# A change to a kernel

A Trainium2 kernel in raw Bass. Each change is traced through the code before it is run; then its result is given, and at the end why.

## The inputs

From the reference program:

~~~python
kernel_name = 'mk_early_fusion_d2_tok_img1024_r4_8a9f63'
~~~

The reference program's inputs, by name, type and shape:

~~~text
x: float32 [32, 3, 96, 96]
txt: float32 [32, 32, 256]
L0_tok_W: float32 [256, 768]
L0_tok_b: float32 [256]
L0_attn_Wq: float32 [256, 256]
L0_attn_bq: float32 [256]
L0_attn_Wk: float32 [256, 256]
L0_attn_bk: float32 [256]
L0_attn_Wv: float32 [256, 256]
L0_attn_bv: float32 [256]
L0_attn_Wo: float32 [256, 256]
L0_attn_bo: float32 [256]
L0_ffn_router_w: float32 [64, 256]
L0_ffn_e_bias: float32 [64]
L0_ffn_Wg: float32 [64, 256, 128]
L0_ffn_Wu: float32 [64, 256, 128]
L0_ffn_Wd: float32 [64, 128, 256]
L0_ffn_SWg: float32 [256, 256]
L0_ffn_SWu: float32 [256, 256]
L0_ffn_SWd: float32 [256, 256]
L1_attn_W_A: float32 [16, 256]
L1_attn_W_V: float32 [256, 256]
L1_attn_W_O: float32 [256, 256]
L1_attn_b_O: float32 [256]
L1_ffn_W1: float32 [8, 256, 1024]
L1_ffn_b1: float32 [8, 1024]
L1_ffn_W2: float32 [8, 1024, 256]
L1_ffn_b2: float32 [8, 256]
L1_ffn_Wr: float32 [256, 8]
L1_ffn_br: float32 [8]
~~~

## The kernel

This version passes the check below. Parts that the changes do not touch are left out, as marked.

~~~python
import concourse.bass as bass
from concourse import mybir
from contextlib import ExitStack
import numpy as np
P = 128
D = 256
DC = D // P
B = 32
NPATCH = 36
NTXT = 32
S = NPATCH + NTXT
T = B * S
NT = T // P
# ... lines 14 to 21 left out
E0, K0, I0 = 64, 8, 128
G0, KG = 8, 4
SCALE0 = 2.5
REPLACED = -3e38
E1, F1 = 8, 1024
FC1 = F1 // P
SLOTS0 = ((T * K0 + E0 * (P - 1)) // P + 7) // 8 * 8
# ... lines 29 to 31 left out
TOK0 = T // 2
EBLK = 8
ABLK = 4
# ... lines 35 to 40 left out
fp16 = mybir.dt.float16
# ... lines 42 to 47 left out
def constants():
# ... lines 49 to 56 left out
    parts = {
# ... lines 58 to 64 left out
        "group_before": np.tile((g[None, :] < g[:, None]).reshape(1, -1) * 1.0, (P, 1)),
# ... lines 66 to 82 left out
def early_fusion(nc, a, out, upto=99):
    ctx = ExitStack()
    with ctx:
        k = {}
        def sb(name, shape, dt=fp32, stack=ctx):
            return stack.enter_context(nc.sbuf_tensor(name, shape, dt))
# ... lines 89 to 105 left out
        def const(name, cols=None):
# ... lines 107 to 127 left out
def embed_and_norm(nc, a, k):
# ... lines 129 to 133 left out
    with ExitStack() as st:
        sb = lambda n, s, d=fp32: k["sb"](n, s, d, st)
# ... lines 136 to 142 left out
        ps = st.enter_context(nc.psum_tensor("emb_ps", [P, 2, 512], fp32))
# ... lines 144 to 157 left out
        with nc.Block() as block:
            @block.sync
            def _(sp):
# ... lines 161 to 173 left out
                sp.dma_start(attn["bo"][:, :], a["bo"].broadcast_to([P, D])).then_inc(attn_in, 16)
# ... lines 175 to 258 left out
            def _(dve):
                for i in range(NB):
# ... lines 261 to 275 left out
                    for t in range(lo, hi):
                        nc.vector.tensor_scalar(xn[:, t, :], h[:, t, :], mv[:, t, 0:1], rstd[:, t:t + 1],
                                                ALU.subtract, ALU.mult).then_inc(normed, 1)
def window_attention(nc, a, k, m, aT, wo):
# ... lines 280 to 284 left out
    with ExitStack() as st:
        sb = lambda n, s, d=fp32: k["sb"](f"wa_{n}", s, d, st)
# ... lines 287 to 309 left out
        def jobs(step, first, last):
            before = ("v", step) if step < ABLK else None
# ... lines 312 to 337 left out
        with nc.Block() as block:
            @block.sync
            def _(sp):
                sp.dma_start(wo[:, :, :], a["wo"]).then_inc(m["routing_in"], 16)
                sp.dma_start(m["router"][:, :, :], a["router"]).then_inc(m["routing_in"], 16)
                sp.dma_start(m["e_bias"][:, :], a["e_bias"].broadcast_to([P, E0])).then_inc(m["routing_in"], 16)
# ... lines 344 to 346 left out
            def _(pool):
# ... lines 348 to 351 left out
                def add_bias(t):
                    nc.gpsimd.tensor_tensor(h[:, t, :], h[:, t, :], bo[:, :], ALU.add).then_inc(biased, 1)
                def body(blk, table):
                    for step in range(UNITS):
# ... lines 356 to 363 left out
                        if not (isinstance(blk, int) and blk == 0 and step < 2):
                            pool.wait_ge(scored, blk * UNITS + step - 1)
                        nc.gpsimd.tensor_tensor(
                            kheads[:, step % 2, :, :],
                            kT[:, c, b * S:(b + 1) * S].unsqueeze(1).broadcast_to([P, HC, S]),
                            head_of, ALU.mult).then_inc(keys_spread, 1)
# ... lines 370 to 378 left out
            def _(pe):
# ... lines 380 to 422 left out
                def body(blk, table):
                    start = isinstance(blk, int) and blk == 0
                    for step in range(UNITS):
                        c, b = step // ABLK, step % ABLK
                        before, behind, late = table[step]
# ... lines 428 to 439 left out
                        mm.then_inc(scored, 1)
# ... lines 441 to 463 left out
            def _(dve):
                def normalise(unit, slot):
                    dve.wait_ge(weighted, unit + 1)
                    out3 = pout[0:S, 0:HC * VW].rearrange("q (m v) -> q m v", v=VW)
                    nc.vector.reciprocal(invsum[:, slot, :], out3[:, :, HD]).then_inc(inverted, 1)
                    dve.wait_ge(inverted, unit + 1)
                    nc.vector.tensor_tensor(outs[:, slot, :].rearrange("q (m v) -> q m v", v=HD), out3[:, :, 0:HD],
                                            invsum[:, slot, :].unsqueeze(2).broadcast_to([S, HC, HD]),
                                            ALU.mult).then_inc(normalised, 1)
                def body(blk, table):
                    start = isinstance(blk, int) and blk == 0
                    for step in range(UNITS):
                        unit = blk * UNITS + step
                        scores = pscore[0:S, step % 2, :, 0:4 * S].rearrange("q g (m n) -> q g m n", n=S)
                        dve.wait_ge(scored, unit + 1)
                        if not (start and step < 4):
                            dve.wait_ge(turned, unit - 3)
                        nc.vector.tensor_tensor(four(probs[:, step % 4, :, :]), scores,
                                                k["const"]("mask").unsqueeze(1).unsqueeze(1)
                                                .broadcast_to([S, 2, HC // 2, S]), ALU.add).then_inc(masked, 1)
# ... lines 484 to 487 left out
                        nc.vector.tensor_tensor(probs[:, step % 4, :, :], probs[:, step % 4, :, :],
                                                peak[:, step % 2, :].unsqueeze(2).broadcast_to([S, HC, S]),
                                                ALU.subtract).then_inc(shifted, 1)
# ... lines 491 to 496 left out
            def _(act):
                scale = float(HD) ** -0.5
# ... lines 499 to 517 left out
                def exp(unit, slot):
                    act.wait_ge(shifted, unit + 1)
                    nc.scalar.activation(probs[:, slot, :, :], probs[:, slot, :, :], ACT.Exp, scale=scale)\
                        .then_inc(exped, 1)
                def move_turned(unit, slot):
                    act.wait_ge(turned, unit + 1)
                    nc.scalar.activation(four(probsT[:, slot, :, :]),
# ... lines 525 to 532 left out
                def body(blk, table):
                    start = isinstance(blk, int) and blk == 0
                    for step in range(UNITS):
                        unit = blk * UNITS + step
                        before, behind, late = table[step]
                        if before:
                            move_job(blk, *before)
# ... lines 540 to 553 left out
                    if step < 1:
                        exp(n_units - 1, 3)
                    if step < 2:
                        move_turned(n_units + step - 2, step % 2)
def places(k, st, name, E, K, n_slots):
    sb = lambda n, s, d=fp32: k["sb"](f"{name}_{n}", s, d, st)
    return dict(
# ... lines 561 to 571 stand in the diff
        slot=sb("slot", [P, NT, K]), slot_i=sb("slot_i", [P, NT, K], i32),
        hi_i=sb("hi_i", [P, NT, K], i32), lo_i=sb("lo_i", [P, NT, K], i32),
        hi_pair=sb("hi_pair", [P, NT, K, 2], fp16), lo_pair=sb("lo_pair", [P, NT, K, 2], fp16),
        below=sb("below", [P, E]), tile_expert=sb("tile_expert", [P, 2]),
    )
def count_places_1(nc, dve, link, r, prank, ptotal, ranks_ready, totals_ready):
    vt = nc.vector.tensor_tensor
    upto = r["upto"]
    dve.wait_ge(totals_ready, 1)
    link(nc.vector.tensor_tensor_scan(upto[:, :], r["carry"][:, :], ptotal, 0.0, ALU.mult, ALU.add))
    by_expert = upto[:, :].rearrange("p (e t) -> p e t", t=NT)
    by_tile = upto[:, :].rearrange("p (e t) -> p t e", t=NT)
    link(nc.vector.tensor_scalar(r["tiles_i"][:, :], by_expert[:, :, NT - 1], float(P - 1), None, ALU.add))
    link(nc.vector.tensor_scalar(r["tiles_i"][:, :], r["tiles_i"][:, :], 7, None, ALU.arith_shift_right))
    link(nc.vector.tensor_copy(r["tiles"][:, :], r["tiles_i"][:, :]))
    link(nc.vector.tensor_tensor_scan(r["ends"][:, :], r["tiles"][:, :], r["zeros"][:, :], 0.0, ALU.add, ALU.add))
    link(vt(r["base"][:, :], r["ends"][:, :], r["tiles"][:, :], ALU.subtract))
    link(nc.vector.tensor_scalar(r["base"][:, :], r["base"][:, :], float(P), None, ALU.mult))
    dve.wait_ge(ranks_ready, 1)
    link(vt(r["rank"][:, :, :], prank.rearrange("p (t e) -> p t e", e=E1), by_tile, ALU.add))
    link(vt(r["rank"][:, :, :], r["rank"][:, :, :], r["base"][:, :].unsqueeze(1).broadcast_to([P, NT, E1]), ALU.add))
    link(vt(r["rank"][:, :, :], r["rank"][:, :, :], r["chosen"][:, :, :], ALU.mult))
    link(nc.vector.tensor_reduce(r["slot"][:, :, 0], r["rank"][:, :, :], AX.X, ALU.max))
    link(nc.vector.tensor_copy(r["slot_i"][:, :, :], r["slot"][:, :, :]))
    link(nc.vector.tensor_scalar(r["hi_i"][:, :, :], r["slot_i"][:, :, :], 7, None, ALU.arith_shift_right))
    link(nc.vector.tensor_scalar(r["lo_i"][:, :, :], r["slot_i"][:, :, :], P - 1, None, ALU.bitwise_and))
    link(nc.vector.tensor_copy(r["hi_h"][:, :], r["hi_i"][:, :, 0]))
    link(nc.vector.tensor_copy(r["lo_h"][:, :], r["lo_i"][:, :, 0]))
def one_hots_1(nc, dve, k, r, link, hot):
    vt = nc.vector.tensor_tensor
    iota = r["iota_h"]
    for lo, hi in HOT_PARTS:
        n = hi - lo
        wide = lambda x, m: x[:, lo:hi].unsqueeze(2).broadcast_to([P, n, m])
        vt(r["lo_hot"][:, lo:hi, :], iota[:, 0:P].unsqueeze(1).broadcast_to([P, n, P]), wide(r["lo_h"], P), ALU.is_equal)
        link(vt(r["hi_is"][:, lo:hi, :], iota[:, 0:SLOTS1].unsqueeze(1).broadcast_to([P, n, SLOTS1]),
                wide(r["hi_h"], SLOTS1), ALU.is_equal))
        vt(r["hi_hot"][:, lo:hi, :], r["hi_is"][:, lo:hi, :], wide(r["token_h"], SLOTS1), ALU.mult).then_inc(hot, 1)
def gather_table_1(nc, pe, r, ptable, hot, tabled):
    for part, (lo, hi) in enumerate(HOT_PARTS):
        pe.wait_ge(hot, part + 1)
        for t in range(lo, hi):
# ... lines 614 to 649 stand in the diff
    E = r["E"]
    for q in range(2):
        link(nc.vector.tensor_scalar(r["below"][:, :], r["ends"][:, :], k["const"]("slot_tile")[:, q:q + 1], None,
                                     ALU.is_le, ALU.add, accum_out=r["tile_expert"][:, q:q + 1]))
    nc.vector.tensor_scalar(r["tile_expert"][:, :], r["tile_expert"][:, :], float(E - 1), None, ALU.min)\
        .then_inc(counted, 1)
def turn_experts(nc, k, pe, r, prow, counted, row_turned):
    pe.wait_ge(counted, 1)
    for q in range(2):
        mm = nc.tensor.matmul(prow[:, q * P:(q + 1) * P], r["tile_expert"][:, q:q + 1], k["const"]("ident"),
                              start=True, stop=True)
    mm.then_inc(row_turned, 1)
def banks(ps, E):
    per = 512 // E
    for t0 in range(0, NT, per):
        n = min(per, NT - t0)
        b = t0 // per
        yield t0, n, ps[:, b, 0:n * E].rearrange("p (t e) -> p t e", e=E)
def attention_and_mixture_0(nc, a, k):
    with ExitStack() as st:
        sb = lambda n, s, d=fp32: k["sb"](f"m0_{n}", s, d, st)
        x_rows = nc.dram_tensor("m0_x_rows", (T, D), fp32).ap()
        y_rows = nc.dram_tensor("m0_y_rows", (SLOTS0 * P, D), fp32).ap()
        coef = sb("coef", [P, NT, E0])
        ids = sb("ids", [P, SLOTS0], u32)
        tile_expert_row = sb("tile_expert_row", [1, 2 * P], i32)
        r = places(k, st, "m0", E0, K0, SLOTS0)
        with ExitStack() as js:
            jb = lambda n, s, d=fp32: k["sb"](f"m0_{n}", s, d, js)
            m = dict(coef=coef, ids=ids, tile_expert_row=tile_expert_row, x_rows=x_rows,
                     router=jb("router", [P, DC, E0]), e_bias=jb("e_bias", [P, E0]),
# ... lines 681 to 687 left out
        expert_tiles_0(nc, a, k, ids, tile_expert_row, x_rows, y_rows, r, coef, wt)
        clear_sems(nc, k)
        roll_layer(nc, a, k, r, wt, y_rows)
def join_and_route(nc, k, m, r, aT, wo):
    h, xn, xT = k["h"], k["xn"], k["xT"]
    ident = k["const"]("ident")
    coef, ids, tile_expert_row, x_rows = m["coef"], m["ids"], m["tile_expert_row"], m["x_rows"]
    router, e_bias, up, down = m["router"], m["e_bias"], m["up"], m["down"]
# ... lines 696 to 701 stand in the diff
        eps, std, rstd = rb("eps", [P, 1]), rb("std", [P, NT]), rb("rstd", [P, NT])
        score = rb("score", [P, NT, E0])
        biased = rb("biased", [P, NT, E0])
        top1, low1 = rb("top1", [P, NT * G0, 4]), rb("low1", [P, NT * G0, 4])
# ... lines 706 to 712 stand in the diff
        r["hi_hot"] = rb("hi_hot", [P, HOT_BUFS, K0, SLOTS0], fp16)
        gate_act = rb("gate_act", [P, 2, D])
        up_sb = rb("up_sb", [P, 2, D])
        hid = rb("hid", [P, 2, D])
        down_sb = rb("down_sb", [P, 2, D])
        pup = rs.enter_context(nc.psum_tensor("m0_pup", [P, 2, 512], fp32))
        pdown = rs.enter_context(nc.psum_tensor("m0_pdown", [P, 2, 512], fp32))
        pcount = rs.enter_context(nc.psum_tensor("m0_pcount", [P, 3, 512], fp32))
        ptable = rs.enter_context(nc.psum_tensor("m0_ptable", [P, 512], fp32))
# ... lines 722 to 731 stand in the diff
            def _(sp):
                for t in range(NT):
                    sp.wait_ge(normed, t + 1)
                    sp.dma_start(x_rows[t * P:(t + 1) * P, :], xn[:, t, :]).then_inc(rows_out, 16)
                sp.wait_ge(rows_out, NT * 16)
# ... lines 737 to 745 stand in the diff
                    if t >= 2:
                        pool.wait_ge(down_done, t - 1)
                    nc.gpsimd.tensor_tensor(hid[:, t % 2, :], gate_act[:, t % 2, :], up_sb[:, t % 2, :],
                                            ALU.mult).then_inc(hid_ready, 1)
                    if t >= 1:
                        pool.wait_ge(down_moved, t)
                        nc.gpsimd.tensor_tensor(h[:, t - 1, :], h[:, t - 1, :], down_sb[:, (t - 1) % 2, :],
                                                ALU.add).then_inc(shared_added, 1)
                pool.wait_ge(down_moved, NT)
                nc.gpsimd.tensor_tensor(h[:, NT - 1, :], h[:, NT - 1, :], down_sb[:, (NT - 1) % 2, :],
                                        ALU.add).then_inc(shared_added, 1)
            @block.scalar
            def _(act):
                act.wait_ge(eps_set, 1)
                def score_bank(n):
                    t0, count, ap = list(banks(pcount, E0))[n]
                    act.wait_ge(logits, t0 + count)
                    nc.scalar.activation(score[:, t0:t0 + count, :], ap, ACT.Sigmoid).then_inc(scored, 1)
# ... lines 764 to 778 left out
                for t in range(NT):
                    act.wait_ge(up_done, t + 1)
                    if t >= 2:
                        act.wait_ge(hid_ready, t - 1)
                    nc.scalar.activation(gate_act[:, t % 2, :], pup[:, t % 2, 0:D], ACT.Silu)
# ... lines 784 to 791 stand in the diff
                    if t >= 2:
                        pe.wait_ge(added, t - 1)
                    for c in range(DC):
                        mm = nc.tensor.matmul(pproj[:, t % 2, 0:D], aT[:, c, t * P:(t + 1) * P], wo[:, c, :],
                                              start=(c == 0), stop=(c == DC - 1))
# ... lines 797 to 804 left out
                def route(t):
                    pe.wait_ge(turn_moved, t + 1)
                    for c in range(DC):
                        mm = nc.tensor.matmul(pcount[:, t // 8, (t % 8) * E0:(t % 8 + 1) * E0],
# ... lines 809 to 813 left out
                for i in range(NT + BEHIND):
                    if i < NT:
                        project(i)
                    for lo, hi in BATCHES:
                        if i == hi - 1 + BEHIND:
                            for t in range(lo, hi):
                                turn(t)
# ... lines 821 to 831 stand in the diff
                    if t >= 2:
                        pe.wait_ge(down_moved, t - 1)
                    for c in range(DC):
                        mm = nc.tensor.matmul(pdown[:, t % 2, 0:D], hid[:, t % 2, c * P:(c + 1) * P], down[:, c, :],
# ... lines 836 to 842 stand in the diff
                    for f in range(4):
                        for c in range(DC):
                            mm = nc.tensor.matmul(pup[:, t % 2, f * P:(f + 1) * P], up[:, c, f * P:(f + 1) * P],
                                                  xT[:, c, t * P:(t + 1) * P], start=(c == 0), stop=(c == DC - 1))
                    mm.then_inc(up_done, 1)
# ... lines 848 to 862 stand in the diff
                    dve.wait_ge(projected, t + 1)
                    nc.vector.tensor_tensor(h[:, t, :], h[:, t, :], pproj[:, t % 2, 0:D], ALU.add).then_inc(added, 1)
                def state(t):
                    dve.wait_ge(added, t + 1)
                    nc.vector.bn_stats(stats[:, t, :], h[:, t, :]).then_inc(stated, 1)
# ... lines 868 to 870 left out
                def normalise(n):
# ... lines 872 to 876 left out
                    for t in range(lo, hi):
                        nc.vector.tensor_scalar(xn[:, t, :], h[:, t, :], mv[:, t, 0:1], rstd[:, t:t + 1],
                                                ALU.subtract, ALU.mult).then_inc(normed, 1)
                for i in range(NT + 3):
                    if i < NT:
                        add(i)
# ... lines 883 to 890 left out
                def link(ins):
                    done[0] += 1
                    ins.then_inc(chain, 1)
                    dve.wait_ge(chain, done[0])
                vt = nc.vector.tensor_tensor
                dve.wait_ge(routing_in, 80)
                dve.wait_ge(scored, 3)
                link(vt(biased[:, :, :], score[:, :, :], e_bias[:, :].unsqueeze(1).broadcast_to([P, NT, E0]), ALU.add))
                b8 = biased[:, :, :].rearrange("p t (g e) -> p (t g) e", g=G0)
# ... lines 900 to 907 left out
                link(vt(low3[:, :], low2[:, :, 0], low2[:, :, 1], ALU.max))
                link(vt(low3[:, :], low3[:, :], mid3[:, :], ALU.max))
                link(vt(group[:, :, :].rearrange("p t g -> p (t g)"), top3[:, :], low3[:, :], ALU.add))
                g_in = group[:, :, :].unsqueeze(3).broadcast_to([P, NT, G0, G0])
                g_other = group[:, :, :].unsqueeze(2).broadcast_to([P, NT, G0, G0])
# ... lines 913 to 920 stand in the diff
                link(nc.vector.tensor_scalar(kept[:, :], kept[:, :], float(KG), None, ALU.is_lt))
                link(vt(b8, b8, kept[:, :].unsqueeze(2).broadcast_to([P, NT * G0, E0 // G0]), ALU.mult))
                for t in range(NT):
                    last = nc.vector.max(best8[:, t, :], biased[:, t, :])
                link(last)
# ... lines 926 to 943 stand in the diff
        u = t % HOT_BUFS
        act.wait_ge(low_found, t + 1)
        if t >= HOT_BUFS:
            act.wait_ge(hot_used, t - HOT_BUFS + 1)
        nc.scalar.activation(r["lo_hot"][:, u, :, :], r["lo_is"][:, u, :, :], ACT.Copy, scale=token[:, t:t + 1])\
            .then_inc(low_ready, 1)
def one_hots_0(nc, dve, r, low_found, low_ready, hot, hot_used):
    def hots(out, n, pair):
        by_pair = r["iota_h"][:, 0:n].rearrange("p (n two) -> p n two", two=2)
        return nc.vector.tensor_tensor(out.rearrange("p k (n two) -> p k n two", two=2),
                                       by_pair.unsqueeze(1).broadcast_to([P, K0, n // 2, 2]),
                                       pair.unsqueeze(2).broadcast_to([P, K0, n // 2, 2]), ALU.is_equal)
    for t in range(NT):
        u = t % HOT_BUFS
        if t >= HOT_BUFS:
            dve.wait_ge(low_ready, t - HOT_BUFS + 1)
        hots(r["lo_is"][:, u, :, :], P, r["lo_pair"][:, t, :, :]).then_inc(low_found, 1)
        if t >= HOT_BUFS:
            dve.wait_ge(hot_used, t - HOT_BUFS + 1)
        hots(r["hi_hot"][:, u, :, :], r["n_slots"], r["hi_pair"][:, t, :, :]).then_inc(hot, 1)
def gather_table_0(nc, pe, r, ptable, hot, low_ready, hot_used, tabled, tiles=range(NT)):
    for t in tiles:
        u = t % HOT_BUFS
        pe.wait_ge(hot, t + 1)
        pe.wait_ge(low_ready, t + 1)
        for kk in range(K0):
            mm = nc.tensor.matmul(ptable[:, 0:r["n_slots"]], r["lo_hot"][:, u, kk, :], r["hi_hot"][:, u, kk, :],
                                  start=(t == 0 and kk == 0), stop=(t == NT - 1 and kk == K0 - 1))
        mm.then_inc(tabled if t == NT - 1 else hot_used, 1)
def expert_tiles_0(nc, a, k, ids, tile_expert_row, x_rows, y_rows, r, coef, wt):
    ident = k["const"]("ident")
    R = 8
    ROUNDS = SLOTS0 // R
# ... lines 977 to 980 left out
    with ExitStack() as es:
        sb = lambda n, s, d=fp32: k["sb"](f"x0_{n}", s, d, es)
# ... lines 983 to 989 left out
        same = sb("same", [P, K0, E0])
# ... lines 991 to 994 left out
        (indexed, gathers, turned, turn_moved, up_done, gated, hid_ready, down_done, down_moved, late_in, weighed) = sems(
            nc, k, "x0", "indexed gathers turned turn_moved up_done gated hid_ready down_done down_moved late_in weighed")
# ... lines 997 to 999 left out
        with nc.Block() as block:
# ... lines 1001 to 1006 left out
            def _(sp):
                def expert_of(n, s):
                    return sp.value_load(tile_expert_row[0:1, bass.ds(s * ROUNDS + n, 1)], min_val=0, max_val=E0 - 1)
# ... lines 1010 to 1016 left out
                sp.dma_start(late["b_o"][:, :], a["b_o"].broadcast_to([P, D])).then_inc(late_in, 16)
                sp.dma_start(late["br"][:, :], a["br"].broadcast_to([P, E1])).then_inc(late_in, 16)
# ... lines 1019 to 1026 left out
            def _(pool):
                def take_ids(n, s):
                    nc.gpsimd.tensor_copy(idx[:, s:s + 1], ids[:, bass.ds(s * ROUNDS + n, 1)]).then_inc(indexed, 1)
# ... lines 1030 to 1045 left out
            def _(pe):
# ... lines 1047 to 1053 left out
                def up(j, s, rnd, early):
# ... lines 1055 to 1063 left out
                    mm.then_inc(up_done, 1)
# ... lines 1065 to 1082 left out
            def _(act):
                def move_turned(first, j, s):
                    act.wait_ge(turned, j + 1)
                    if not first:
                        act.wait_ge(up_done, j - R + 1)
                    nc.scalar.activation(xt[:, s, :], pturn[:, s % 2, 0:D], ACT.Copy).then_inc(turn_moved, 1)
                def silu(early, j, s):
                    act.wait_ge(up_done, j + 1)
# ... lines 1091 to 1130 left out
                def link(ins):
                    done[0] += 1
                    ins.then_inc(weighed, 1)
                    dve.wait_ge(weighed, done[0])
# ... lines 1135 to 1139 left out
                        ins = nc.vector.tensor_tensor(same[:, :, :], r["rank"][:, t, :].unsqueeze(1).broadcast_to([P, K0, E0]),
                                                      r["slot8"][:, t, :].unsqueeze(2).broadcast_to([P, K0, E0]),
                                                      ALU.is_equal)
# ... lines 1143 to 1179 left out
def roll_layer(nc, a, k, r, wt, y_rows):
# ... lines 1181 to 1210 left out
    with ExitStack() as st:
        sb = lambda n, s, d=fp32: k["sb"](f"rl_{n}", s, d, st)
# ... lines 1213 to 1226 left out
        pz = st.enter_context(nc.psum_tensor("rl_pz", [P, 512], fp32))
# ... lines 1228 to 1233 left out
        (indexed, set_up, added, in_measured, out_measured, logged, rooted, scaled, normed, turned, turn_moved, z_done, z_moved,
         z_shifted, exped, z_normed, z_turned, zt_moved, zf_done, zf_moved, v_done, v_moved, forwarded, terms, multiplied,
         inverted, out_moved, projected, proj_added, logits, rows_out, chain, biased) = sems(
# ... lines 1237 to 1242 left out
        with nc.Block() as block:
# ... lines 1244 to 1257 left out
            def _(pool):
                nc.gpsimd.tensor_copy(idx[:, :], r["slot"][:, :, :].rearrange("p t k -> p (t k)")).then_inc(indexed, 1)
                nc.gpsimd.memset(eps[:, :], EPS).then_inc(set_up, 1)
                pool.wait_ge(indexed, 1)
                def add_bias(t):
                    pool.wait_ge(normed, turn_at["in", t] + 1)
                    nc.gpsimd.tensor_tensor(h[:, t, :], h[:, t, :], late["b_o"][:, :], ALU.add).then_inc(biased, 1)
# ... lines 1265 to 1278 left out
            def _(pe):
# ... lines 1280 to 1287 left out
                def mix_logits(g):
# ... lines 1289 to 1291 left out
                    for c in range(DC):
                        mm = nc.tensor.matmul(pz[0:H, 0:GC], late["w_a"][:, c, :], xT[:, c, g * GC:(g + 1) * GC],
# ... lines 1294 to 1312 left out
                def turn_mix(g):
                    pe.wait_ge(z_normed, g + 1)
                    for b in range(GI):
                        mm = nc.tensor.transpose(pz[0:S, b * H:(b + 1) * H], z[:, b, :], ident[0:H, 0:H])
                    mm.then_inc(z_turned, 1)
                def forward_mix(g):
                    pe.wait_ge(zt_moved, g + 1)
                    for part in range(2):
                        mm = nc.tensor.matmul(pz[0:NF, (1 + part) * GI * H:(2 + part) * GI * H], fwd[part],
# ... lines 1322 to 1340 left out
                        for c in range(DC):
                            mm = nc.tensor.matmul(pr[:, s, :], aT[:, c, t * P:(t + 1) * P], late["w_o"][:, c, :],
                                                  start=(c == 0), stop=(c == DC - 1))
                    mm.then_inc(projected, 1)
                def fill(g, n):
# ... lines 1346 to 1358 stand in the diff
                    for c in range(DC):
                        mm = nc.tensor.matmul(plog[:, t * E1:(t + 1) * E1], x4[:, t % 3, c * P:(c + 1) * P],
                                              late["wr"][:, c, :], start=(c == 0), stop=(c == DC - 1))
                    mm.then_inc(logits, 1)
                for i in range(STEPS):
                    g1, g2, g3 = i - 1, i - 2, i - 3
                    has1, has2 = 0 <= g1 < NG, 0 <= g2 < NG
# ... lines 1366 to 1399 left out
            def _(act):
# ... lines 1401 to 1405 left out
                def move_mix(g):
# ... lines 1407 to 1409 left out
                    nc.scalar.activation(z[:, :, :].rearrange("m b s -> m (b s)"), pz[0:H, 0:GC], ACT.Copy,
                                         scale=float(HD) ** -0.5).then_inc(z_moved, 1)
# ... lines 1412 to 1451 left out
                act.wait_ge(set_up, 1)
# ... lines 1453 to 1483 left out
            def _(dve):
                done = [0]
                def link(ins):
                    done[0] += 1
                    ins.then_inc(chain, 1)
                    dve.wait_ge(chain, done[0])
                def combine(t):
                    dve.wait_ge(y_in[t % YR], (t // YR + 1) * K0 * 16)
                    for kk in range(K0):
                        if kk:
                            dve.wait_ge(added, t * K0 + kk)
                        nc.vector.scalar_tensor_tensor(h[:, t, :], y[:, t % YR, kk, :], wt[:, t, kk:kk + 1], h[:, t, :],
                                                       ALU.mult, ALU.add).then_inc(added, 1)
# ... lines 1497 to 1502 left out
                def scale(kind, ts):
# ... lines 1504 to 1506 left out
                    nc.vector.scalar_tensor_tensor(shift[:, which, a:z], mv[:, which, a:z, 0], -1.0, rstd[:, which, a:z],
                                                   ALU.mult, ALU.mult).then_inc(scaled, 1)
                def mix_shift(g):
                    dve.wait_ge(z_moved, g + 1)
                    link(nc.vector.tensor_reduce(zpeak[:, :], z[:, :, :], AX.X, ALU.max))
                    nc.vector.tensor_tensor(z[:, :, :], z[:, :, :], zpeak[:, :].unsqueeze(2).broadcast_to([H, GI, S]),
                                            ALU.subtract).then_inc(z_shifted, 1)
                def mix_norm(g):
# ... lines 1515 to 1517 left out
                    nc.vector.tensor_tensor(z[:, :, :], z[:, :, :], zsum[:, :].unsqueeze(2).broadcast_to([H, GI, S]),
                                            ALU.mult).then_inc(z_normed, 1)
                def add_projected(m, ts):
                    dve.wait_ge(projected, m + 1)
                    dve.wait_ge(biased, ts[-1] + 1)
                    nc.vector.tensor_tensor(h[:, ts[0]:ts[-1] + 1, :], h[:, ts[0]:ts[-1] + 1, :], pr[:, 0:len(ts), :],
                                            ALU.add).then_inc(proj_added, 1)
                def multiply(g, p):
# ... lines 1526 to 1540 left out
                    nc.vector.tensor_tensor(prod[:, s, 0, :, :].rearrange("f b n -> f (b n)"), term[:, s, 0, :], term[:, s, 1, :],
                                            ALU.subtract).then_inc(multiplied, 1)
                    nc.vector.tensor_tensor(prod[:, s, 1, :, :].rearrange("f b n -> f (b n)"), term[:, s, 2, :], term[:, s, 3, :],
                                            ALU.add).then_inc(multiplied, 1)
# ... lines 1545 to 1574 left out
def mixture_1(nc, a, k):
    h = k["h"]
    with ExitStack() as st:
        sb = lambda n, s, d=fp32: k["sb"](f"m1_{n}", s, d, st)
        x_rows = k["x_rows_1"]
        gate = sb("gate", [P, NT])
        ids, ids_out = sb("ids", [P, SLOTS1], u32), sb("ids_out", [P, SLOTS1], u32)
# ... lines 1582 to 1584 left out
        r["chosen_b"] = sb("chosen_b", [P, NT, E1], bf16)
        r["rank_b"], r["ones_b"] = sb("rank_b", [P, P], bf16), sb("ones_b", [P, P], bf16)
        r["iota_h"], r["token_h"] = sb("iota_h", [P, P], fp16), sb("token_h", [P, NT], fp16)
        r["carry"], r["upto"] = sb("carry", [P, E1 * NT]), sb("upto", [P, E1 * NT])
        r["tiles"], r["tiles_i"] = sb("tiles", [P, E1]), sb("tiles_i", [P, E1], i32)
        r["zeros"], r["ends"], r["base"] = (sb(n, [P, E1]) for n in ("zeros", "ends", "base"))
        r["slot"], r["slot_i"] = sb("slot", [P, NT, 1]), sb("slot_i", [P, NT, 1], i32)
# ... lines 1592 to 1597 left out
        with ExitStack() as rs:
            rb = lambda n, s, d=fp32: k["sb"](f"m1_{n}", s, d, rs)
# ... lines 1600 to 1605 left out
            ptotal = rs.enter_context(nc.psum_tensor("m1_ptotal", [P, 512], fp32))[:, 0:NT * E1]
            ptable = rs.enter_context(nc.psum_tensor("m1_ptable", [P, 512], fp32))
            prow = rs.enter_context(nc.psum_tensor("m1_prow", [1, 512], fp32))
            (chain, shifted, exped, chosen_ready, set_up, carried, ranks, totals, hot, tabled, experts_counted,
             row_turned) = sems(nc, k, "m1r", "chain shifted exped chosen_ready set_up carried ranks totals hot tabled "
                                "experts_counted row_turned")
            with nc.Block() as block:
                @block.gpsimd
                def _(pool):
                    nc.gpsimd.memset(r["ones_b"][:, :], 1.0).then_inc(set_up, 1)
                    nc.gpsimd.tensor_scalar(r["rank_b"][:, :], k["const"]("before"), 1.0, None, ALU.subtract)\
                        .then_inc(set_up, 1)
                    nc.gpsimd.memset(r["carry"][:, :], 1.0).then_inc(carried, 1)
                    pool.wait_ge(carried, 1)
                    nc.gpsimd.memset(r["carry"][:, :].rearrange("p (e t) -> p e t", t=NT)[:, :, 0], 0.0).then_inc(set_up, 1)
                    nc.gpsimd.memset(r["zeros"][:, :], 0.0).then_inc(set_up, 1)
                    nc.gpsimd.tensor_copy(r["iota_h"][:, :], k["const"]("iota")[:, 0:P]).then_inc(set_up, 1)
                    nc.gpsimd.tensor_copy(r["token_h"][:, :], k["const"]("token_1")).then_inc(set_up, 1)
# ... lines 1624 to 1628 left out
                def _(pe):
                    pe.wait_ge(set_up, 2)
                    pe.wait_ge(chosen_ready, 1)
                    nc.tensor.matmul(ptotal, r["ones_b"][:, :], r["chosen_b"][:, :, :].rearrange("p t e -> p e t"),
                                     start=True, stop=True).then_inc(totals, 1)
                    nc.tensor.matmul(prank, r["rank_b"][:, :], r["chosen_b"][:, :, :].rearrange("p t e -> p (t e)"),
                                     start=True, stop=True).then_inc(ranks, 1)
# ... lines 1636 to 1638 left out
                def _(dve):
                    done = [0]
                    def link(ins):
                        done[0] += 1
                        ins.then_inc(chain, 1)
                        dve.wait_ge(chain, done[0])
# ... lines 1645 to 1650 left out
                    vt(logit[:, :, :], logit[:, :, :], wide(peak), ALU.subtract).then_inc(shifted, 1)
                    dve.wait_ge(shifted, 1)
                    link(nc.vector.tensor_reduce(peak[:, :], order[:, :, :], AX.X, ALU.max))
                    vt(r["chosen_b"][:, :, :], order[:, :, :], wide(peak), ALU.is_equal).then_inc(chosen_ready, 1)
# ... lines 1655 to 1658 left out
                    dve.wait_ge(set_up, 6)
# ... lines 1660 to 1662 left out
                    dve.wait_ge(row_turned, 1)
                    link(nc.vector.tensor_copy(tile_expert_row[:, :], prow[:, 0:2 * P]))
                    dve.wait_ge(tabled, 1)
                    nc.vector.tensor_scalar(late_half[:, :], ptable[:, 0:SLOTS1], 0.0, None, ALU.is_gt)
                    link(nc.vector.tensor_scalar(unused[:, :], ptable[:, 0:SLOTS1], 0.0, k["const"]("beyond")[:, 0:1],
                                                 ALU.is_equal, ALU.mult))
# ... lines 1669 to 1674 left out
def expert_tiles_1(nc, a, k, r, gate, ids, ids_out, tile_expert_row, x_rows, w1, w2, b1, b2):
# ... lines 1676 to 1681 left out
    with ExitStack() as es:
        sb = lambda n, s, d=fp32: k["sb"](f"x1_{n}", s, d, es)
# ... lines 1684 to 1695 left out
        (placed, gate_hot, gate_tabled, gate_moved, turned, turn_moved, up_done, hid_ready, down_done, down_moved,
         finished) = sems(nc, k, "x1", "placed gate_hot gate_tabled gate_moved turned turn_moved up_done hid_ready down_done down_moved finished")
# ... lines 1698 to 1704 left out
        with nc.Block() as block:
# ... lines 1706 to 1712 left out
            def _(sp):
# ... lines 1714 to 1718 left out
                def load_down(e, s, fresh):
                    sp.dma_start(w2[:, s, :, :], a["w2"][bass.ds(e, 1), :, :, :].rearrange("o p c n -> (o p) c n"),
                                 cond=fresh).then_inc(w2_in[s], 16)
                    sp.dma_start(b2[:, s, :], a["b2"][bass.ds(e, 1), :].broadcast_to([P, D])).then_inc(w2_in[s], 16)
# ... lines 1723 to 1774 left out
            def _(pe):
# ... lines 1776 to 1782 left out
                def up(s, rnd, j, first):
                    pe.wait_ge(w1_in[s], (rnd + 1) * 32)
                    pe.wait_ge(turn_moved, j + 1)
                    for half in range(FC1 // HB):
# ... lines 1787 to 1793 left out
                        mm.then_inc(up_done, 1)
# ... lines 1795 to 1831 left out
            def _(act):
                def body(first, n):
                    for s in range(R):
                        j = n * R + s
                        act.wait_ge(turned, j + 1)
                        if not first:
                            act.wait_ge(up_done, (j - R + 1) * 2)
# ... lines 1839 to 1842 left out
                        for f in range(FC1):
                            if f % HB == 0:
                                act.wait_ge(up_done, j * 2 + f // HB + 1)
# ... lines 1846 to 1851 left out
            def _(dve):
                def finish(j):
# ... lines 1854 to 1858 left out
                    nc.vector.tensor_tensor(y[:, s, :], pdown[:, s, 0:D], b2[:, s, :], ALU.add).then_inc(down_moved, 1)
                    dve.wait_ge(down_moved, j + 1)
                    dve.wait_ge(h_in[s], (j // R + 1) * 16)
                    nc.vector.scalar_tensor_tensor(y[:, s, :], y[:, s, :], gate_row[:, column(j):column(j) + 1], hr[:, s, :],
                                                   ALU.mult, ALU.add).then_inc(finished, 1)
                iota = k["const"]("iota")
                nc.vector.tensor_copy(lo[:, :], r["lo_i"][:, :, 0]).then_inc(placed, 1)
                nc.vector.tensor_copy(hi[:, :], r["hi_i"][:, :, 0]).then_inc(placed, 1)
                dve.wait_ge(placed, 2)
                for t in range(NT):
                    nc.vector.tensor_scalar(lo_gate[:, t, :], iota[:, 0:P], lo[:, t:t + 1], None, ALU.is_equal)
                    nc.vector.tensor_scalar(hi_gate[:, t, :], iota[:, 0:SLOTS1], hi[:, t:t + 1], gate[:, t:t + 1],
                                            ALU.is_equal, ALU.mult).then_inc(gate_hot, 1)
# ... lines 1872 to 1924 left out
~~~

## The check

Each version is built for the chip and then run in the instruction-level simulator with its race detector on. The run must end, and the outputs must be finite and agree with the reference within bounds. A version can fail by a data race, a semaphore race, a deadlock, NaN or inf, wrong values, a read of memory that it has not written, or a refusal by the build. The simulator fills memory that was never written with NaN and refuses most reads of bytes that still belong to an earlier tile.

## Change 1, to the kernel above

~~~diff
--- before.py
+++ after.py
@@ -561,11 +561,10 @@
         E=E, K=K, n_slots=n_slots, token="token" if K == K0 else "token_1",
         chosen=sb("chosen", [P, NT, E]),
         chosen_b=sb("chosen_b", [P, NT, E], bf16),
-        before_b=sb("before_b", [P, P], bf16),
+        not_before_b=sb("not_before_b", [P, P], bf16),
         ones_b=sb("ones_b", [P, P], bf16),
         iota_h=sb("iota_h", [P, SLOTS0], fp16),
         rank=sb("rank", [P, NT, E]),
-        off=sb("off", [P, NT + 1, E]),
         tiles=sb("tiles", [P, E]), tiles_i=sb("tiles_i", [P, E], i32),
         zeros=sb("zeros", [P, E]), ends=sb("ends", [P, E]), base=sb("base", [P, E]),
         slot8=sb("slot8", [P, NT, 8]),
@@ -614,36 +613,28 @@
             mm = nc.tensor.matmul(ptable[:, 0:SLOTS1], r["lo_hot"][:, t, :], r["hi_hot"][:, t, :],
                                   start=(t == 0), stop=(t == NT - 1))
     mm.then_inc(tabled, 1)
-def count_places(nc, dve, link, r, pcount, ranks_ready, totals_ready, ranks_out):
+def count_places(nc, dve, link, r, pcount, ptotal, ranks_ready, totals_ready):
     E, K = r["E"], r["K"]
-    dve.wait_ge(ranks_ready, 1)
-    for t0, n, ap in banks(pcount, E):
-        last = nc.vector.tensor_copy(r["rank"][:, t0:t0 + n, :], ap)
-    link(last)
-    last_out = nc.vector.memset(r["off"][:, 0, :], 0.0)
-    last_out.then_inc(ranks_out, 1)
     dve.wait_ge(totals_ready, 1)
-    link(nc.vector.memset(r["zeros"][:, :], 0.0))
-    for t0, n, ap in banks(pcount, E):
-        for t in range(t0, t0 + n):
-            link(nc.vector.tensor_tensor(r["off"][:, t + 1, :], r["off"][:, t, :], ap[:, t - t0, :], ALU.add))
-    link(nc.vector.tensor_scalar(r["tiles_i"][:, :], r["off"][:, NT, :], float(P - 1), None, ALU.add))
+    link(nc.vector.tensor_scalar(r["tiles_i"][:, :], ptotal, float(P - 1), None, ALU.add))
     link(nc.vector.tensor_scalar(r["tiles_i"][:, :], r["tiles_i"][:, :], 7, None, ALU.arith_shift_right))
     link(nc.vector.tensor_copy(r["tiles"][:, :], r["tiles_i"][:, :]))
     link(nc.vector.tensor_tensor_scan(r["ends"][:, :], r["tiles"][:, :], r["zeros"][:, :], 0.0, ALU.add, ALU.add))
     link(nc.vector.tensor_tensor(r["base"][:, :], r["ends"][:, :], r["tiles"][:, :], ALU.subtract))
     link(nc.vector.tensor_scalar(r["base"][:, :], r["base"][:, :], float(P), 1.0, ALU.mult, ALU.add))
-    link(nc.vector.tensor_tensor(r["rank"][:, :, :], r["rank"][:, :, :], r["off"][:, 0:NT, :], ALU.add))
-    link(nc.vector.tensor_tensor(r["rank"][:, :, :], r["rank"][:, :, :],
-                                 r["base"][:, :].unsqueeze(1).broadcast_to([P, NT, E]), ALU.add))
+    dve.wait_ge(ranks_ready, 1)
+    for t0, n, ap in banks(pcount, E):
+        last = nc.vector.tensor_tensor(r["rank"][:, t0:t0 + n, :], ap, r["base"][:, :].unsqueeze(1).broadcast_to([P, n, E]),
+                                       ALU.add)
+    link(last)
     link(nc.vector.tensor_tensor(r["rank"][:, :, :], r["rank"][:, :, :], r["chosen"][:, :, :], ALU.mult))
     for t in range(NT):
         last = nc.vector.max(r["slot8"][:, t, :], r["rank"][:, t, :])
     link(last)
-    link(nc.vector.tensor_scalar(r["slot"][:, :, :], r["slot8"][:, :, 0:K], 1.0, None, ALU.subtract))
-    link(nc.vector.tensor_copy(r["slot_i"][:, :, :], r["slot"][:, :, :]))
+    link(nc.vector.tensor_scalar(r["slot_i"][:, :, :], r["slot8"][:, :, 0:K], 1.0, None, ALU.subtract))
+    nc.vector.tensor_scalar(r["slot"][:, :, :], r["slot8"][:, :, 0:K], 1.0, None, ALU.subtract)
+    nc.vector.tensor_scalar(r["lo_i"][:, :, :], r["slot_i"][:, :, :], P - 1, None, ALU.bitwise_and)
     link(nc.vector.tensor_scalar(r["hi_i"][:, :, :], r["slot_i"][:, :, :], 7, None, ALU.arith_shift_right))
-    link(nc.vector.tensor_scalar(r["lo_i"][:, :, :], r["slot_i"][:, :, :], P - 1, None, ALU.bitwise_and))
     nc.vector.tensor_copy(r["lo_pair"][:, :, :, :], r["lo_i"][:, :, :].unsqueeze(3).broadcast_to([P, NT, K, 2]))
     link(nc.vector.tensor_copy(r["hi_pair"][:, :, :, :], r["hi_i"][:, :, :].unsqueeze(3).broadcast_to([P, NT, K, 2])))
 def tile_experts(nc, k, link, r, counted):
@@ -696,6 +687,7 @@
     routing_in = m["routing_in"]
     BATCHES = [(0, 2), (2, 6), (6, 10), (10, 14), (14, NT)]
     batch_of = {t: n for n, (lo, hi) in enumerate(BATCHES) for t in range(lo, hi)}
+    BETWEEN = {12: (0, 1), 13: (2, 3, 4), 14: (5, 6, 7), 15: (8, 9, 10), 16: (11, 12, 13), "rest": (14, 15, 16)}
     with ExitStack() as rs:
         rb = lambda n, s, d=fp32: k["sb"](f"m0_{n}", s, d, rs)
         stats, mv = rb("stats", [P, NT, 6]), rb("mv", [P, NT, 2])
@@ -706,7 +698,10 @@
         top2, low2, mid2 = (rb(n, [P, NT * G0, 2]) for n in ("top2", "low2", "mid2"))
         top3, low3, mid3 = (rb(n, [P, NT * G0]) for n in ("top3", "low3", "mid3"))
         group = rb("group", [P, NT, G0])
-        above, level = (rb(n, [P, NT, G0 * G0]) for n in ("above", "level"))
+        above, level = (rb(n, [P, NT, G0 * G0], fp16) for n in ("above", "level"))
+        group_before_h = rb("group_before_h", [P, G0 * G0], fp16)
+        chosen_et, upto_et = rb("chosen_et", [P, E0 * NT], bf16), rb("upto_et", [P, E0 * NT], bf16)
+        carry = rb("carry", [P, E0 * NT], bf16)
         kept = rb("kept", [P, NT * G0])
         best8 = rb("best8", [P, NT, 8])
         r["lo_is"], r["lo_hot"] = rb("lo_is", [P, HOT_BUFS, K0, P], fp16), rb("lo_hot", [P, HOT_BUFS, K0, P], fp16)
@@ -722,10 +717,10 @@
         pproj, pturn = pup, pdown
         prow = pcount[0:1, 2, 128:128 + 2 * P]
         (projected, added, stated, measured, eps_set, rooted, inverted, normed, turned, turn_moved, rows_out, logits, scored,
-         chain, chosen_ready, set_up, ranks, ranks_out, totals, hot, hot_used, tabled, experts_counted, row_turned, up_done,
+         chain, chosen_ready, carried, summed, set_up, ranks, totals, hot, hot_used, tabled, experts_counted, row_turned, up_done,
          low_found, low_ready, up_moved, hid_ready, down_done, down_moved, shared_added) = sems(
             nc, k, "m0r", "projected added stated measured eps_set rooted inverted normed turned turn_moved rows_out logits "
-            "scored chain chosen_ready set_up ranks ranks_out totals hot hot_used tabled experts_counted row_turned up_done "
+            "scored chain chosen_ready carried summed set_up ranks totals hot hot_used tabled experts_counted row_turned up_done "
             "low_found low_ready up_moved hid_ready down_done down_moved shared_added")
         with nc.Block() as block:
             @block.sync
@@ -737,9 +732,15 @@
             @block.gpsimd
             def _(pool):
                 nc.gpsimd.memset(eps[:, :], EPS).then_inc(eps_set, 1)
-                nc.gpsimd.tensor_copy(r["before_b"][:, :], k["const"]("before")).then_inc(set_up, 1)
+                nc.gpsimd.tensor_scalar(r["not_before_b"][:, :], k["const"]("before"), 1.0, None, ALU.subtract)\
+                    .then_inc(set_up, 1)
                 nc.gpsimd.memset(r["ones_b"][:, :], 1.0).then_inc(set_up, 1)
                 nc.gpsimd.tensor_copy(r["iota_h"][:, :], k["const"]("iota")).then_inc(set_up, 1)
+                nc.gpsimd.tensor_copy(group_before_h[:, :], k["const"]("group_before")).then_inc(set_up, 1)
+                nc.gpsimd.memset(r["zeros"][:, :], 0.0).then_inc(set_up, 1)
+                nc.gpsimd.memset(carry[:, :], 1.0).then_inc(carried, 1)
+                pool.wait_ge(carried, 1)
+                nc.gpsimd.memset(carry[:, :].rearrange("p (e t) -> p e t", t=NT)[:, :, 0], 0.0).then_inc(set_up, 1)
                 pool.wait_ge(normed, NT)
                 for t in range(NT):
                     pool.wait_ge(up_moved, t + 1)
@@ -784,8 +785,9 @@
                     nc.scalar.activation(up_sb[:, t % 2, :], pup[:, t % 2, D:2 * D], ACT.Copy).then_inc(up_moved, 1)
                     if t >= 1:
                         move_down(t - 1)
+                    low_hots_0(nc, act, k, r, low_found, low_ready, hot_used, BETWEEN.get(t, ()))
                 move_down(NT - 1)
-                low_hots_0(nc, act, k, r, low_found, low_ready, hot_used)
+                low_hots_0(nc, act, k, r, low_found, low_ready, hot_used, BETWEEN["rest"])
             @block.tensor
             def _(pe):
                 def project(t):
@@ -821,11 +823,11 @@
                                 if t >= 1:
                                     route(t - 1)
                 route(NT - 1)
-                def counts(lhsT):
+                def counts(lhsT, marks, first):
+                    by_tile = marks[:, :].rearrange("p (e t) -> p t e", t=NT)
                     for t0, n, _ in banks(pcount, E0):
-                        mm = nc.tensor.matmul(pcount[:, t0 // 8, 0:n * E0], lhsT,
-                                              r["chosen_b"][:, t0:t0 + n, :].rearrange("p t e -> p (t e)"),
-                                              start=True, stop=True)
+                        mm = nc.tensor.matmul(pcount[:, t0 // 8, 0:n * E0], lhsT, by_tile[:, t0:t0 + n, :],
+                                              start=first, stop=not first)
                     return mm
                 def shared_down(t):
                     pe.wait_ge(hid_ready, t + 1)
@@ -836,7 +838,7 @@
                                               start=(c == 0), stop=(c == DC - 1))
                     mm.then_inc(down_done, 1)
                 pe.wait_ge(added, NT)
-                RANKED = 9
+                RANKED = 8
                 for t in range(NT):
                     if t >= 2:
                         pe.wait_ge(up_moved, t - 1)
@@ -848,15 +850,18 @@
                     if t >= 1:
                         shared_down(t - 1)
                     if t == RANKED:
-                        pe.wait_ge(set_up, 3)
+                        pe.wait_ge(set_up, 6)
                         pe.wait_ge(chosen_ready, 1)
-                        counts(r["before_b"][:, :]).then_inc(ranks, 1)
-                    if t == RANKED + 1:
-                        pe.wait_ge(ranks_out, 1)
-                        counts(r["ones_b"][:, :]).then_inc(totals, 1)
+                        counts(r["not_before_b"][:, :], chosen_et, True)
+                        pe.wait_ge(summed, 1)
+                        nc.tensor.matmul(ptable[:, 0:E0], r["ones_b"][:, :],
+                                         upto_et[:, :].rearrange("p (e t) -> p e t", t=NT)[:, :, NT - 1],
+                                         start=True, stop=True).then_inc(totals, 1)
+                        counts(r["ones_b"][:, :], upto_et, False).then_inc(ranks, 1)
+                    gather_table_0(nc, pe, r, ptable, hot, low_ready, hot_used, tabled, BETWEEN.get(t, ()))
                 shared_down(NT - 1)
+                gather_table_0(nc, pe, r, ptable, hot, low_ready, hot_used, tabled, BETWEEN["rest"])
                 turn_experts(nc, k, pe, r, prow, experts_counted, row_turned)
-                gather_table_0(nc, pe, r, ptable, hot, low_ready, hot_used, tabled)
             @block.vector
             def _(dve):
                 def add(t):
@@ -913,8 +918,9 @@
                 four = lambda x: x[:, :, :].rearrange("p t (g o) -> p t g o", g=G0)
                 vt(four(above), g_other, g_in, ALU.is_gt)
                 link(vt(four(level), g_other, g_in, ALU.is_equal))
+                dve.wait_ge(set_up, 6)
                 link(vt(level[:, :, :], level[:, :, :],
-                        k["const"]("group_before").unsqueeze(1).broadcast_to([P, NT, G0 * G0]), ALU.mult))
+                        group_before_h[:, :].unsqueeze(1).broadcast_to([P, NT, G0 * G0]), ALU.mult))
                 link(vt(above[:, :, :], above[:, :, :], level[:, :, :], ALU.add))
                 link(nc.vector.tensor_reduce(kept[:, :], above[:, :, :].rearrange("p t (g o) -> p (t g) o", g=G0),
                                              AX.X, ALU.add))
@@ -926,18 +932,20 @@
                 for t in range(NT):
                     last = nc.vector.match_replace(r["rank"][:, t, :], best8[:, t, :], biased[:, t, :], REPLACED)
                 link(last)
-                nc.vector.tensor_scalar(r["chosen_b"][:, :, :], r["rank"][:, :, :], REPLACED, None, ALU.is_equal)\
-                    .then_inc(chosen_ready, 1)
+                nc.vector.tensor_scalar(chosen_et[:, :].rearrange("p (e t) -> p t e", t=NT), r["rank"][:, :, :], REPLACED, None,
+                                        ALU.is_equal).then_inc(chosen_ready, 1)
+                dve.wait_ge(chosen_ready, 1)
+                nc.vector.tensor_tensor_scan(upto_et[:, :], carry[:, :], chosen_et[:, :], 0.0, ALU.mult, ALU.add)\
+                    .then_inc(summed, 1)
                 link(nc.vector.tensor_scalar(r["chosen"][:, :, :], r["rank"][:, :, :], REPLACED, None, ALU.is_equal))
+                count_places(nc, dve, link, r, pcount, ptable[:, 0:E0], ranks, totals)
+                one_hots_0(nc, dve, r, low_found, low_ready, hot, hot_used)
+                tile_experts(nc, k, link, r, experts_counted)
                 link(vt(coef[:, :, :], score[:, :, :], r["chosen"][:, :, :], ALU.mult))
-                count_places(nc, dve, link, r, pcount, ranks, totals, ranks_out)
-                dve.wait_ge(set_up, 3)
-                tile_experts(nc, k, link, r, experts_counted)
-                one_hots_0(nc, dve, r, low_found, low_ready, hot, hot_used)
+                dve.wait_ge(tabled, 1)
+                link(nc.vector.tensor_scalar(ids[:, :], ptable[:, 0:SLOTS0], float(TOK0), None, ALU.add))
                 dve.wait_ge(row_turned, 1)
                 link(nc.vector.tensor_copy(tile_expert_row[:, :], prow))
-                dve.wait_ge(tabled, 1)
-                link(nc.vector.tensor_scalar(ids[:, :], ptable[:, 0:SLOTS0], float(TOK0), None, ALU.add))
 def low_hots_0(nc, act, k, r, low_found, low_ready, hot_used, tiles=range(NT)):
     token = k["const"](r["token"])
     for t in tiles:
@@ -1346,13 +1354,13 @@
                     if 0 < g <= NG:
                         pe.wait_ge(zf_moved, g)
                     for _ in range(n):
-                        nc.tensor.matmul(pz[:, :], r["before_b"][:, :], filler, start=True, stop=True)
+                        nc.tensor.matmul(pz[:, :], r["not_before_b"][:, :], filler, start=True, stop=True)
                 def fill_mid(g, n):
                     if not 0 <= g < NG:
                         return fill(g, n)
                     pe.wait_ge(z_moved, g + 1)
                     for _ in range(n):
-                        nc.tensor.matmul(pz[:, :], r["before_b"][:, :], filler, start=True, stop=True)
+                        nc.tensor.matmul(pz[:, :], r["not_before_b"][:, :], filler, start=True, stop=True)
                 filler = r["chosen_b"][:, :, :].rearrange("p t e -> p (t e)")[:, 0:512]
                 def choose(t):
                     pe.wait_ge(turn_moved, turn_at["out", t] + 1)
~~~

### Trace

1. Hunks in order.
 - `places`: `before_b` becomes `not_before_b`; `off` goes; `chosen_b` stays allocated.
 - `count_places`: takes `ptotal`; drops the `off` loop, the `zeros` memset and `ranks_out`; rank comes from PSUM plus base; slot, lo and hi are reordered.
 - `join_and_route` buffers: `BETWEEN`; fp16 `above`/`level`; new `group_before_h`, `chosen_et`, `upto_et`, `carry`.
 - Semaphores: `carried` and `summed` added, `ranks_out` removed.
 - Pool: six `set_up` increments.
 - ACT: `low_hots_0` split by `BETWEEN`.
 - PE: `counts(lhsT, marks, first)`, `RANKED = 8`, totals in `ptable`, gathers interleaved, `turn_experts` last.
 - DVE: `set_up` wait moved; `chosen_et` replaces the write of `chosen_b`; scan; tail reordered.
 - `roll_layer`: fillers use `not_before_b`; the moving operand `filler` still views `r["chosen_b"]`.

2. Setup count. Pool increments `set_up` for `not_before_b`, `ones_b`, `iota_h`, `group_before_h`, `zeros` and the second `carry` memset: six. DVE and PE both wait for 6. The two overlapping `carry` memsets are separated by `pool.wait_ge(carried, 1)`. The DVE wait precedes its first read of `group_before_h`, and also those of `zeros`, `carry` and `iota_h`. Closed.

3. Is the arithmetic right? `carry` is 0 at t=0 of each expert and 1 elsewhere, in (e t) order with NT=17, so the scan gives per-partition counts up to and including tile t, at most 17, exact in bf16. `not_before_b` holds 0 where before and -1 elsewhere. The sum of its product with `chosen_et` and of `ones_b` with `upto_et` is earlier tiles plus earlier partitions of this tile. Base adds 1, and the slot lines subtract 1. `upto_et` at t=16 times ones gives expert totals. Values agree with the old form.

4. Accumulation bits. First `counts` uses `start=True, stop=False` on pcount banks 0, 1, 2 (512, 512 and 64 columns); the second uses `start=False`. In between comes only a matmul into `ptable`, another bank. The Trainium skill's PSUM page says a starting matmul clears bits of its own bank only, so the open groups survive. `pup` 2 + `pdown` 2 + `pcount` 3 + `ptable` 1 = 8 banks, all distinct. pcount's old logits were consumed by the sigmoids before `scored` 3, hence before `chosen_ready`. Closed.

5. Is `ptable` reused too early? DVE reads `ptable[:, 0:E0]` in the first linked instruction after `totals`. PE's gather of tile 0 waits `hot` 1, which DVE issues only after many links beyond that read. Gather groups start only at t=0, kk=0; interleaved matmuls write pup and pdown. `ids` reads `ptable` after `tabled`. Closed.

6. Deadlock by hand at t=12. PE issues up(12) giving `up_done` 13, then `shared_down(11)` giving `down_done` 12, then waits `hot` and `low_ready` for tiles 0 and 1. ACT at t=12 needs `up_done` 13 and `hid_ready` 11, then `move_down(11)`, then makes those tiles. Pool's `hid_ready` 12 needs `up_moved` 12, from ACT's t=11. Nothing waits ahead.
 t=13: tiles 2, 3, 4 on both engines; any `hot_used` wait concerns an earlier tile, which PE gathers in list order after waiting for DVE's `hot` and needing of ACT only work already done.
 End: tiles 14 to 16 follow `shared_down(16)` and `move_down(16)`. The lists cover 0 to 16 once. `HOT_BUFS` is in a left-out line, but any positive value waits only on earlier tiles.
 At t=8 PE waits for `chosen_ready` and `summed`; the DVE routing before these needs no later PE work. DVE then runs one-hots, `tile_experts`, coef, waits `tabled`, then `row_turned`; PE gathers, then `turn_experts`. Consistent.

7. DVE hazards. `chosen_et` is waited for before the scan reads it. `chosen` is linked before rank is overwritten. In `count_places`, `slot_i` is linked before `lo_i` and `hi_i`; the unlinked `slot` and `lo_i` precede a linked `hi_i` on the strict FIFO DVE queue, and `lo_pair` comes after that wait, as with the `last` groups. The rank add has one PSUM input and one SBUF input, which is legal. `turn_experts` overwrites pcount bank 2 after `counted`, which follows the rank reads. Closed.

8. Build questions. The moving operand `by_tile[:, t0:t0 + n, :]` is 8 × 64 with free-dim steps 1 and 17: partitions stay in dim 0 and 512 columns fit a bank. fp16 `above` reduces into fp32 `kept`. The scan's bf16 output could meet a precision check of the builder; no printed line shows one refusing a scan, so this stays a minor uncertainty. Space: `off` saves 18·64·4 = 4608 bytes, `above`/`level` save 4352; additions are 128 + 3·2176 = 6656. Net smaller.

9. Who reads `before_b`, `off` or `chosen_b` now? `before_b` is renamed in both fillers, and `not_before_b` is written by pool in the same `r`, which lives through `roll_layer`. `chosen_b` differs. The old writer, `nc.vector.tensor_scalar(r["chosen_b"][:, :, :], ...)`, is deleted and its replacement writes `chosen_et`, a separate buffer on the inner stack `rs`. Who still reads `chosen_b`? `filler = r["chosen_b"][:, :, :].rearrange("p t e -> p (t e)")[:, 0:512]`, in `roll_layer`, which receives the `r` built by `places(k, st, "m0", ...)`.

10. Does another writer exist? `mixture_1` assigns its own `r["chosen_b"] = sb("chosen_b", ...)`, named m1, written by its own `is_equal`; it comes later and is another tensor. No printed line writes m0's `chosen_b`. The fillers `nc.tensor.matmul(pz[:, :], r["not_before_b"][:, :], filler, start=True, stop=True)` thus stream 512 bf16 columns per partition that this kernel never wrote under that tensor. Fill counts `n` come from left-out lines, but the helpers exist to run in the step loop.

11. Could the read be harmless? The product lands in `pz` with `start=True`, and real uses such as `mix_logits` overwrite what they read, so output values need not change. The check still counts a read of unwritten memory as a failure; those bytes are NaN or an earlier tensor's leftovers.

12. Weighing. Routing, counts, gather interleaving and semaphores close. The certain fault is the filler's moving operand, left without its writer, met in `roll_layer` on every schedule. The forecast is a read of never-written memory; NaN reported at the matmul is the nearest alternative, and a builder precision refusal a remote one.

Verdict before the run: it reads memory that it has not written, or goes out of bounds (chance of passing: 6 in 100).

### Result

The version read memory that it had not written, or went out of bounds.

~~~text
RuntimeError: Attempt to read data for sbuf tensor m0_chosen_b (id: 35) accessed memory that's potentially conflicting with
  - patches (line 88, 
~~~

## Trying a fix

Steps 9 and 10 found it: `m0_chosen_b` is what `filler` reads, and its unwritten bytes still belong to `patches`. A repair can supply 512 written bf16 columns outliving `rs`; placing `chosen_et` in `r["chosen_b"]` does so without another instruction. No other printed read lost its writer.

~~~diff
--- before.py
+++ after.py
@@ -701,5 +701,6 @@
         above, level = (rb(n, [P, NT, G0 * G0], fp16) for n in ("above", "level"))
         group_before_h = rb("group_before_h", [P, G0 * G0], fp16)
-        chosen_et, upto_et = rb("chosen_et", [P, E0 * NT], bf16), rb("upto_et", [P, E0 * NT], bf16)
+        chosen_et = r["chosen_b"][:, :, :].rearrange("p t e -> p (t e)")
+        upto_et = rb("upto_et", [P, E0 * NT], bf16)
         carry = rb("carry", [P, E0 * NT], bf16)
         kept = rb("kept", [P, NT * G0])
~~~

The `is_equal` write now fills all 1088 columns of `m0_chosen_b` with 0 or 1, in a block before the fillers, so their 512 columns are written and finite. The flat view has the shape of the old buffer, so the scan and both rearranges keep their indexing, and 2176 bytes per partition are freed in `rs`. What remains is a later fault in `roll_layer` or `mixture_1` that the stop hid; little there changed. Chance of passing: 90 in 100.

The patched version passed the check.

The run confirms that the filler read was the only fault the check met; the patched version was not run on a chip. The patch cures it and adds no wait: the marks are written where `filler` reads them, now in expert-major order. Nothing of the change is given up. A second `is_equal` write into `r["chosen_b"]` beside `chosen_et` would be another place to mend, at the cost of one more DVE instruction.

## Why change 1 failed

The rule is the check's own: most reads of bytes that still belong to an earlier tile are refused, whether or not the value read matters, and the filler matmul's read is one of them. Before the change, the DVE's `is_equal` write into `r["chosen_b"]` in `join_and_route` covered the whole tensor in an earlier block, and that protected the fillers.

A chip would most likely give the same results (not run): the filler product goes to `pz` with `start=True`, its value has no printed use, and the Trainium skill's PSUM page says such a matmul overwrites its output. The consumers of `pz` in left-out lines are not visible.

The trace in hindsight. The forecast was right. Step 9 decided it, and step 10 excluded another printed writer. The result settles step 11's alternative between NaN and leftovers in favour of leftovers. The pass of the patched version bears out the closures of steps 2 to 7 under the check, and settles step 8's doubt about the scan's bf16 output. Steps 2, 4, 5 and 8 hold on recount. Step 6 could not see the value of `HOT_BUFS` and argued for any positive one, and step 10 left the filler counts `n`, as step 11 did the other uses of `pz`, to left-out lines.

To carry over. When a change moves a result into a new buffer but leaves the old one allocated, search every later function for reads of the old name, including operands whose values do not matter, such as filler matmuls.
